# A change to a kernel

A Trainium2 kernel in raw Bass. Each change is traced through the code before it is run; then its result is given, and at the end why.

## The inputs

The reference program's inputs, by name, type and shape:

~~~text
L0_attn_hidden_states: float32 [16, 512, 128]
L0_attn_Wq: float32 [128, 128]
L0_attn_Wk: float32 [128, 128]
L0_attn_Wv: float32 [128, 128]
L0_attn_Wb: float32 [128, 16]
L0_attn_Wo: float32 [128, 128]
L0_attn_ln1: float32 [128]
L0_attn_ln2: float32 [128]
L0_attn_Wg: float32 [128, 512]
L0_attn_Wu: float32 [128, 512]
L0_attn_Wd: float32 [512, 128]
L0_ffn_weight_fp8: float32 [128, 128]
L0_ffn_bias: float32 [128]
L0_ffn_input_scale: float32 [1]
L0_ffn_weight_scale: float32 [1]
~~~

## The kernel

This version passes the check below. Parts that the changes do not touch are left out, as marked.

~~~python
from contextlib import ExitStack
import concourse.bass as bass
from concourse import mybir
P = 128
F32 = mybir.dt.float32
BF16 = mybir.dt.bfloat16
I32 = mybir.dt.int32
ALU = mybir.AluOpType
ACT = mybir.ActivationFunctionType
AX_X = mybir.AxisListType.X
RMS_EPS = 1e-6
LN_EPS = 1e-5
FP8_MAX = 448.0
FP8_MIN_NORMAL = 2.0 ** -6
EXPONENT_BITS = 0x7F800000
ROUND_TO_4_BITS = 1.5 * 2.0 ** 20
RSQRT_SEED = float(0x5F3759DF)
NEWTON_STEPS = 3
NORM_OPS = 4 + 3 * NEWTON_STEPS
NORM_SLOTS = (1, 2, 3, 4, 5, 7, 9, 10, 12, 13, 14, 15, 16)
EXPONENT_SLOT = 45
QUANT_OPS = 4
GATED_SLOTS = (36, 39)
PAIR_SLOT = 29
def build(nc, x, Wq, Wk, Wv, Wb, Wo, ln1, ln2, Wg, Wu, Wd, W8, bias, iscale, wscale, out):
    NB, S, D = x.shape
    H = Wb.shape[1]
    DK = D // H
    F = Wg.shape[1]
    FC = F // P
    PC = 2
    VC = FC - PC
    T = 32
    NSEG = S // T
    C = 4
    NCH = T // C
    SL = NB * H // P
    LB = P // H
    ST = SL * DK * DK
    TOK = NB * T
    J = TOK // P
    R = P // T
    HALF = T // 2
    SCAN_OPS = 3 + C
    SEG_OPS = NCH * SCAN_OPS
    PAIR_ROW = [0] * C
    for j in range(1, C):
        PAIR_ROW[j] = PAIR_ROW[j - 1] + (C - j) * SL
    PAIRS = PAIR_ROW[C - 1]
    SOLVE_OPS = 2 * (C - 1)
    QK = 2 * SL * T
    COL_X, COL_H, COL_Z, COL_R, COLS = (QK + i * J for i in range(5))
    LANE_DMAS = 16 * 3 * SL
    OUT_DMAS = 16 * 6
    assert D == P and F % P == 0 and SL * P == NB * H and TOK == 512 and FC == 4 and NCH == 8
    ctx = ExitStack()
    with ctx:
        def sb(name, shape, dt=F32):
            return ctx.enter_context(nc.sbuf_tensor(name, shape, dt))
        def psum(name):
            return ctx.enter_context(nc.psum_tensor(name, [P, 512], F32))
        def sem(name):
            return ctx.enter_context(nc.semaphore(name))
        wq, wk, wv, wo = (sb(n, [P, D]) for n in ("wq", "wk", "wv", "wo"))
        wb = sb("wb", [P, H])
        wg, wu = sb("wg", [P, F]), sb("wu", [P, F])
        wd = sb("wd", [P, FC, D])
        w8 = sb("w8", [P, D])
        w8t = sb("w8t", [P, D])
        w8part = [sb(f"w8part{i}", [P, D], BF16) for i in range(3)]
        ln1c, ln2c = sb("ln1c", [P, 1]), sb("ln2c", [P, 1])
        isc, wsc, isc_inv = sb("isc", [P, 1]), sb("wsc", [P, 1]), sb("isc_inv", [P, 1])
        bias_b = sb("bias_b", [P, D])
        ident, identh = sb("ident", [P, P]), sb("identh", [P, P], BF16)
        head_sum = sb("head_sum", [P, 2 * H])
        sumsq, rs = sb("sumsq", [P, COLS]), sb("rs", [P, COLS])
        nmean, nmean_rs = sb("nmean", [P, 2 * J]), sb("nmean_rs", [P, 2 * J])
        rs_qk = rs[:, 0:QK].rearrange("p (n s t) -> p n s t", n=2, s=SL)
        rs_x, rs_h, rs_z, rs_r = (rs[:, c:c + J] for c in (COL_X, COL_H, COL_Z, COL_R))
        xa = [sb(f"xa{p}", [P, J, D]) for p in range(2)]
        xx = sb("xx", [P, J, D], BF16)
        xn = sb("xn", [P, J, D])
        xT = sb("xT", [P, TOK])
        qkvT = sb("qkvT", [P, 3, TOK])
        betaT = sb("betaT", [H, TOK])
        sqT = sb("sqT", [P, 2, TOK])
        ssT = sb("ssT", [P, TOK])
# ... lines 88 to 97 left out
        qs_prod = [sb(f"qs_prod{i}", [P, DK, HALF * SL * DK]) for i in range(2)]
# ... lines 99 to 106 left out
        pool_gate = [sb(f"pool_gate{c}", [P, TOK]) for c in range(PC)]
        pool_up = [sb(f"pool_up{c}", [P, TOK]) for c in range(PC)]
        act = sb("act", [P, FC, TOK])
        zz = sb("zz", [P, 2, J, D], BF16)
        w1 = sb("w1", [P, J, D])
        xs = sb("xs", [P, TOK])
        magic = sb("magic", [P, TOK])
        xq = sb("xq", [P, J, D], BF16)
        xqT = sb("xqT", [P, TOK], BF16)
        w1b = sb("w1b", [P, J, D])
        rr = sb("rr", [P, 2, J, D], BF16)
        yout = sb("yout", [P, J, D])
        ps_x = psum("ps_x")
        ps_p = psum("ps_p")
        ps_g = [psum(f"ps_g{i}") for i in range(2)]
        gate_up_banks = (ps_g, (ps_x, ps_p))
        ps_h = psum("ps_h")
        ps_z = psum("ps_z")
        ps_q = ps_g[0][:, 0:TOK // 2].bitcast(BF16)
        ps_o = ps_p[:, 0:TOK // 2]
        outer_bank, scan_bank = psum("outer_bank"), psum("scan_bank")
        outer = outer_bank[:].rearrange("p (c e) -> p c e", c=C)
        WROWS = 2 * C
        w_at, nu_at, rad_at, newton_at = 0, WROWS * SL * DK, (WROWS + C) * SL * DK, (WROWS + C) * SL * DK + COLS
        assert newton_at + COLS <= 512
        w_chunks = scan_bank[:, w_at:nu_at].rearrange("p (t s k) -> p t s k", s=SL, k=DK)
        nu = scan_bank[:, nu_at:rad_at].rearrange("p (c s v) -> p c s v", s=SL, v=DK)
# ... lines 134 to 136 left out
        d_qkv = nc.dram_tensor("d_qkv", (3, NB, H, DK, T), F32, kind="Internal").ap()
        d_stat = nc.dram_tensor("d_stat", (3, NB, H, T), F32, kind="Internal").ap()
        d_o = nc.dram_tensor("d_o", (NB, H, DK, T), F32, kind="Internal").ap()
        qkv_w_in, w_in, w8_tr = sem("qkv_w_in"), sem("w_in"), sem("w8_tr")
        qkv_w_scaled, w_scaled = sem("qkv_w_scaled"), sem("w_scaled")
        const_ok, init_ok = sem("const_ok"), sem("init_ok")
        norm_ok = sem("norm_ok")
        x_in = [sem(f"x_in{p}") for p in range(2)]
        ssx_ok, xn_ok, xtr_ok, xT_ok = (sem(n) for n in ("ssx_ok", "xn_ok", "xtr_ok", "xT_ok"))
        proj_ok = sem("proj_ok")
        qkv_ok = sem("qkv_ok")
        sqT_ok, ssp_ok, ssT_ok = sem("sqT_ok"), sem("ssp_ok"), sem("ssT_ok")
# ... lines 149 to 155 left out
        qs_ok, osum_ok, o_ok = sem("qs_ok"), sem("osum_ok"), sem("o_ok")
        o_out, oT_in = sem("o_out"), sem("oT_in")
        xr_in = [sem(f"xr_in{p}") for p in range(2)]
        wo_ok, h_ok, ssh_ok, zx_ok = (sem(n) for n in ("wo_ok", "h_ok", "ssh_ok", "zx_ok"))
        y_ok, ytr_ok, yT_ok = (sem(n) for n in ("y_ok", "ytr_ok", "yT_ok"))
        gu_ok, silu_ok, act_ok = sem("gu_ok"), sem("silu_ok"), sem("act_ok")
        up_ok, pool_act_ok = sem("up_ok"), sem("pool_act_ok")
        wd_ok, zmean_ok, ssz_ok = (sem(n) for n in ("wd_ok", "zmean_ok", "ssz_ok"))
        w1_ok, xs_ok = sem("w1_ok"), sem("xs_ok")
        exp_ok, quant_ok = sem("exp_ok"), sem("quant_ok")
        xqtr_ok, xqT_ok, lin_ok, w1b_ok = (sem(n) for n in ("xqtr_ok", "xqT_ok", "lin_ok", "w1b_ok"))
        rmean_ok, ssr_ok = sem("rmean_ok"), sem("ssr_ok")
        yout_ok, y_stored = sem("yout_ok"), sem("y_stored")
        def wait(eng, s, value):
            if not isinstance(value, int) or value > 0:
                eng.wait_ge(s, value)
        def done(v):
            return max(0, min(v, NSEG)) if isinstance(v, int) else v
        FIRST, LAST = -4, NSEG + 4
        def is_first(s):
            return isinstance(s, int) and s == FIRST
        def every_iteration(eng, body, before={}):
            def peeled(s):
                if s in before:
                    before[s]()
                body(s, s % 2, s // 2, lambda d: 0 <= s + d < NSEG)
            for s in range(FIRST, LAST + 1):
                peeled(s)
# ... lines 184 to 188 left out
        QKV_WEIGHTS, WEIGHTS = 16 * len(qkv_loads), 16 * len(loads)
        @block.sync
        def _(sp):
            def load_x(dst, t0, signal):
                for r in range(R):
                    src = x.rearrange("(j r) t d -> r t j d", r=R)[r]
                    sp.dma_start(dst[r * T:(r + 1) * T, :, :], src[bass.ds(t0, T), :, :]).then_inc(signal, 16)
            def body(s, par, pair_of, has):
                def reg(value):
                    if not isinstance(value, int):
                        sp.compute_val(value)
                    return value
                t_in, t_out, t_res = (reg((s + d) * T) if has(d) else 0 for d in (4, -5, -1))
                a_xn, a_o, a_oout, a_wo, a_qkv, a_st, a_raw, a_out, a_rows, a_v, a_x, a_y, a_norm = (reg(v) for v in (
                    done(s + 3), done(s) * 2, done(s) * 16, done(s - 1), (s + 3) * 5, s + 3, (s + 2) * LANE_DMAS,
                    (s + 3) * OUT_DMAS, done(s + 2) * 3, done(s + 2), done(s - 2), done(s - 4), (s + 3) * NORM_OPS + 1))
                if has(4):
                    wait(sp, xn_ok, a_xn)
                    load_x(xa[par], t_in, x_in[par])
                if has(-1):
                    sp.wait_ge(o_ok, a_o)
                    sp.dma_start(d_o.rearrange("(sl b) h v t -> (b h) sl (v t)", sl=SL),
                                 o_lane[:].rearrange("p sl v t -> p sl (v t)")).then_inc(o_out, 16)
                if has(-1):
                    wait(sp, wo_ok, a_x)
                    wait(sp, zx_ok, a_x)
                    load_x(xr[1 - par], t_res, xr_in[1 - par])
                if has(-1):
                    sp.wait_ge(o_out, a_oout)
                    wait(sp, wo_ok, a_wo)
                    sp.dma_start(oT[:].rearrange("p (b t) -> p b t", b=NB),
                                 d_o.rearrange("b h v t -> (h v) b t")).then_inc(oT_in, 16)
                if has(2):
                    sp.wait_ge(qkv_ok, a_qkv)
                    wait(sp, raw_in, a_raw)
                    for n in range(3):
                        sp.dma_start(d_qkv[n].rearrange("b h d t -> (h d) b t"),
                                     qkvT[:, n, :].rearrange("p (b t) -> p b t", b=NB)).then_inc(qkv_out, 16)
                    sp.dma_start(d_stat[0].rearrange("b h t -> h b t"),
                                 betaT[:].rearrange("p (b t) -> p b t", b=NB)).then_inc(qkv_out, 16)
                if has(2):
                    sp.wait_ge(ssT_ok, a_st)
                    wait(sp, raw_in, a_raw)
                    for n in range(2):
                        row = P // 2 + n * 2 * H
                        sp.dma_start(d_stat[1 + n].rearrange("b h t -> h b t"),
                                     ssT[row:row + H, :].rearrange("p (b t) -> p b t", b=NB)).then_inc(qkv_out, 16)
                if has(2):
                    sp.wait_ge(qkv_out, a_out)
                    wait(sp, rows_ok, a_rows)
                    wait(sp, v_ok, a_v)
                    wait(sp, norm_ok, a_norm)
                    for sl in range(SL):
                        lanes = slice(sl * LB, (sl + 1) * LB)
                        sp.dma_start(sumsq[:, 0:QK].rearrange("p (n s t) -> p n s t", n=2, s=SL)[:, :, sl, :],
                                     d_stat[1:3, lanes].rearrange("n b h t -> (b h) n t")).then_inc(raw_in, 16)
                        sp.dma_start(beta[:, sl, :],
                                     d_stat[0, lanes].rearrange("b h t -> (b h) t")).then_inc(raw_in, 16)
                        sp.dma_start(raw[:, :, sl, :, :].rearrange("p n d t -> p n (d t)"),
                                     d_qkv[:, lanes].rearrange("n b h d t -> (b h) n (d t)")).then_inc(raw_in, 16)
                if has(-5):
                    sp.wait_ge(yout_ok, a_y)
                    for r in range(R):
                        dst = out.rearrange("(j r) t d -> r t j d", r=R)[r]
                        sp.dma_start(dst[bass.ds(t_out, T), :, :],
                                     yout[r * T:(r + 1) * T, :, :]).then_inc(y_stored, 16)
            def load(pairs, signal):
                for dst, src in pairs:
                    sp.dma_start(dst, src).then_inc(signal, 16)
# ... lines 258 to 261 left out
        def _(pe):
            mm = nc.tensor.matmul
            def transposes(dst, src, identity, signal):
                for j in range(J):
                    last = nc.tensor.transpose(dst[:, j * P:(j + 1) * P], src[:, j, :], identity[:])
                last.then_inc(signal, 1)
            def sum_read_out(n, half):
                pe.wait_ge(qs_ok, n * 2 + half + 1)
                wait(pe, o_ok, n * 2 + half)
                if half == 0:
                    wait(pe, act_ok, done(n - 1) * VC)
                for k in range(DK):
                    last = mm(ps_o, ident[:], qs_prod[half][:, k, :], start=(k == 0), stop=(k == DK - 1))
                last.then_inc(osum_ok, 1)
            def gate_up(n, c):
                if c == 0:
                    pe.wait_ge(yT_ok, n + 1)
                    wait(pe, act_ok, n * VC)
                    wait(pe, xqT_ok, done(n - 1))
                elif c == 1:
                    wait(pe, ssT_ok, done(n + 5))
                    wait(pe, o_ok, done(n + 2) * 2)
                else:
                    pe.wait_ge(silu_ok, n * FC + c - 1)
                    pe.wait_ge(up_ok, n * PC + c - 1)
                to_gate, to_up = gate_up_banks[c % 2]
                mm(to_gate[:], wg[:, c * P:(c + 1) * P], yT[:], start=True, stop=True)
                mm(to_up[:], wu[:, c * P:(c + 1) * P], yT[:], start=True, stop=True).then_inc(gu_ok, 1)
            def project(n, i):
                w = (wk, wq, wv, wb)[i]
                if i == 0:
                    pe.wait_ge(xT_ok, n + 1)
                    wait(pe, qkv_ok, n * 5)
                elif i >= 2:
                    pe.wait_ge(qkv_ok, n * 5 + i - 1)
                elif i == 1:
                    wait(pe, act_ok, done(n - 4) * VC)
                mm((ps_x, ps_p)[i % 2][0:w.shape[1], :], w[:], xT[:], start=True, stop=True).then_inc(proj_ok, 1)
            def add(dst, src, start):
                return mm(dst[:], ident[:], src[:].rearrange("p j d -> p (j d)"), start=start, stop=False)
            def attention_out(n):
                pe.wait_ge(oT_in, n * 16 + 16)
                for j in range(J):
                    last = mm(ps_h[:, j * P:(j + 1) * P], oT[:, j * P:(j + 1) * P], wo[:], start=False,
                              stop=(j == J - 1))
                last.then_inc(wo_ok, 1)
            def sum_heads(n):
                pe.wait_ge(sqT_ok, n + 1)
                pe.wait_ge(qkv_ok, n * 5 + 3)
                for i in range(2):
                    row = P // 2 + i * 2 * H
                    last = mm(ps_x[row:row + 2 * H, :], head_sum[:], sqT[:, i, :], start=True, stop=True)
                last.then_inc(ssp_ok, 1)
            def linear(n):
                pe.wait_ge(xqT_ok, n + 1)
                for j in range(J):
                    for i, w in enumerate(w8part):
                        last = mm(ps_h[:, j * P:(j + 1) * P], xqT[:, j * P:(j + 1) * P], w[:],
                                  start=False, stop=(j == J - 1 and i == 2))
                last.then_inc(lin_ok, 1)
            def down(n):
                pe.wait_ge(act_ok, n * VC + VC)
                pe.wait_ge(pool_act_ok, n * PC + PC)
                for j in range(J):
                    for c in range(FC):
                        last = mm(ps_z[:, j * P:(j + 1) * P], act[:, c, j * P:(j + 1) * P], wd[:, c, :],
                                  start=False, stop=(j == J - 1 and c == FC - 1))
                last.then_inc(wd_ok, 1)
            pe.wait_ge(const_ok, 8)
            pe.wait_ge(qkv_w_scaled, 4)
            def transpose_w8():
                pe.wait_ge(w_in, WEIGHTS)
                nc.tensor.transpose(ps_z[:, 0:P], w8[:], ident[:]).then_inc(w8_tr, 1)
            def body(s, par, pair_of, has):
                if has(2):
                    pe.wait_ge(xn_ok, s + 3)
                    wait(pe, qkv_ok, (s + 2) * 5)
                    wait(pe, ssT_ok, s + 2)
                    wait(pe, silu_ok, done(s - 2) * FC)
                    transposes(ps_x, xn, ident, xtr_ok)
                if has(-1):
                    sum_read_out(s - 1, 0)
                if has(2):
                    project(s + 2, 0)
                if has(2):
                    wait(pe, o_ok, max(2 * s - 1, 0) if isinstance(s, int) else 2 * s - 1)
                    project(s + 2, 1)
                if has(2):
                    project(s + 2, 2)
                if has(2):
                    project(s + 2, 3)
                if has(-1):
                    wait(pe, qkv_ok, done(s + 3) * 5 - 1)
                    sum_read_out(s - 1, 1)
                if has(2):
                    sum_heads(s + 2)
                if has(-4):
                    pe.wait_ge(quant_ok, (s - 4) * QUANT_OPS + QUANT_OPS)
                    wait(pe, silu_ok, done(s - 2) * FC)
                    wait(pe, xqT_ok, s - 4)
                    transposes(ps_q, xq, identh, xqtr_ok)
                if has(-2):
                    pe.wait_ge(y_ok, s - 1)
                    wait(pe, act_ok, (s - 2) * VC)
                    transposes(ps_g[1], y, ident, ytr_ok)
                if has(-2):
                    gate_up(s - 2, 0)
                    gate_up(s - 2, 1)
                if has(-2):
                    n = s - 2
                    pe.wait_ge(h_ok, n + 1)
                    pe.wait_ge(xr_in[par], pair_of * (16 * R))
                    wait(pe, w1_ok, n)
                    add(ps_z, xr[par], True)
                    add(ps_z, h, False).then_inc(zx_ok, 1)
# ... lines 377 to 379 left out
                if has(-1):
                    pe.wait_ge(xr_in[1 - par], (pair_of + par) * (16 * R))
                    wait(pe, yout_ok, done(s - 4))
                    wait(pe, h_ok, s - 1)
                    add(ps_h, xr[1 - par], True)
                if has(-1):
                    attention_out(s - 1)
                if has(-4):
                    pe.wait_ge(w1b_ok, s - 3)
                    wait(pe, h_ok, done(s))
                    wait(pe, yout_ok, s - 4)
                    add(ps_h, w1b, True)
                if has(-4):
                    linear(s - 4)
                if has(-2):
                    down(s - 2)
            every_iteration(pe, body, {-1: transpose_w8, 1: lambda: pe.wait_ge(w_scaled, 8)})
        @block.scalar
        def _(sc):
            activation = nc.scalar.activation
            RMS = float(D) ** -0.5
            def tiles(func, dst, src, accum=None, bias_of=None, scale_of=None, scale=1.0):
                for j in range(J):
                    more = {} if accum is None else {"accum_out": accum[:, j:j + 1]}
                    if bias_of is not None:
                        more["bias"] = bias_of[:, j:j + 1]
                    last = activation(dst[:, j, :], src[:, j, :], func,
                                      scale=scale if scale_of is None else scale_of[:, j:j + 1], **more)
                return last
            def copy_sums(n, half):
                sc.wait_ge(osum_ok, n * 2 + half + 1)
                if half == 0:
                    wait(sc, o_out, n * 16)
                t0 = half * HALF
                activation(o_lane[:, :, :, t0:t0 + HALF].rearrange("p s v t -> p t (s v)"),
                           ps_o.rearrange("p (t e) -> p t e", t=HALF), ACT.Copy).then_inc(o_ok, 1)
            def silu_gate(n, c):
                sc.wait_ge(gu_ok, n * FC + c + 1)
                from_gate, from_up = gate_up_banks[c % 2]
                if c < PC:
                    wait(sc, pool_act_ok, (n - 1) * PC + c + 1)
                    activation(pool_gate[c][:], from_gate[:], ACT.Silu).then_inc(silu_ok, 1)
                    activation(pool_up[c][:], from_up[:], ACT.Copy).then_inc(up_ok, 1)
                else:
                    wait(sc, act_ok, (n - 1) * VC + c + 1 - PC)
                    activation(gate[c % 2][:], from_gate[:], ACT.Silu).then_inc(silu_ok, 1)
            sc.wait_ge(init_ok, 3)
            def silu_projection(n, i):
                if i == 0:
                    wait(sc, qkv_out, n * OUT_DMAS)
                sc.wait_ge(proj_ok, n * 4 + i + 1)
                activation(qkvT[:, (1, 0, 2)[i], :], (ps_x, ps_p)[i % 2][:], ACT.Silu).then_inc(qkv_ok, 1)
            def body(s, par, pair_of, has):
                if has(2):
                    sc.wait_ge(xtr_ok, s + 3)
                    wait(sc, proj_ok, (s + 2) * 4)
                    activation(xT[:], ps_x[:], ACT.Copy).then_inc(xT_ok, 1)
                if has(2):
                    silu_projection(s + 2, 0)
                if has(-1):
                    copy_sums(s - 1, 0)
                if has(2):
                    silu_projection(s + 2, 1)
                if has(2):
                    sc.wait_ge(qkv_ok, (s + 2) * 5 + 2)
                    wait(sc, ssp_ok, s + 2)
                    activation(sqT[:].rearrange("p n t -> p (n t)"), qkvT[:, 0:2, :].rearrange("p n t -> p (n t)"),
                               ACT.Square).then_inc(sqT_ok, 1)
                if has(2):
                    silu_projection(s + 2, 2)
                if has(2):
                    sc.wait_ge(proj_ok, (s + 2) * 4 + 4)
                    activation(betaT[:], ps_p[0:H, :], ACT.Tanh, scale=0.5).then_inc(qkv_ok, 1)
                if has(1):
                    n = s + 1
                    sc.wait_ge(raw_in, (n + 1) * LANE_DMAS)
                    wait(sc, scan_ok, done(s) * SEG_OPS)
                    wait(sc, u_ok, done(s))
                    for sl in range(SL):
                        last = activation(wu_rows[1 - par][:, :, sl, DK:2 * DK],
                                          raw[:, 2, sl, :, :].rearrange("p d t -> p t d"), ACT.Copy, scale=-1.0)
                    last.then_inc(v_ok, 1)
                if has(2):
                    sc.wait_ge(qkv_ok, (s + 2) * 5 + 4)
                    activation(betaT[:], betaT[:], ACT.Copy, scale=0.5, bias=0.5).then_inc(qkv_ok, 1)
                if has(4):
                    wait(sc, norm_ok, (s + 3) * NORM_OPS + 1)
                    sc.wait_ge(x_in[par], (pair_of + 3) * (16 * R))
                    tiles(ACT.Square, xx, xa[par], accum=sumsq[:, COL_X:COL_X + J], scale=RMS).then_inc(ssx_ok, 1)
                if has(-2):
                    sc.wait_ge(norm_ok, (s + 4) * NORM_OPS)
                    wait(sc, ytr_ok, s - 2)
                    tiles(ACT.Copy, y, h, scale_of=rs_h).then_inc(y_ok, 1)
                if has(-4):
                    sc.wait_ge(xqtr_ok, s - 3)
                    wait(sc, lin_ok, s - 4)
                    activation(xqT[:], ps_q, ACT.Copy).then_inc(xqT_ok, 1)
                if has(-2):
                    sc.wait_ge(ytr_ok, s - 1)
                    wait(sc, gu_ok, (s - 2) * FC)
                    activation(yT[:], ps_g[1][:], ACT.Copy).then_inc(yT_ok, 1)
                if has(-1):
                    copy_sums(s - 1, 1)
                if has(2):
                    sc.wait_ge(ssp_ok, s + 3)
                    activation(ssT[P // 2:P, :], ps_x[P // 2:P, :], ACT.Copy).then_inc(ssT_ok, 1)
                if has(-3):
                    sc.wait_ge(norm_ok, (s + 4) * NORM_OPS)
                    wait(sc, w1b_ok, s - 3)
                    tiles(ACT.Identity, w1, tok_z, scale_of=rs_z, bias_of=nmean_rs[:, 0:J]).then_inc(w1_ok, 1)
                if has(-2):
                    silu_gate(s - 2, 0)
                if has(-2):
                    silu_gate(s - 2, 1)
                if has(-3):
                    sc.wait_ge(w1_ok, s - 2)
                    wait(sc, quant_ok, (s - 3) * QUANT_OPS)
                    activation(xs[:], w1[:].rearrange("p j d -> p (j d)"), ACT.Copy,
                               scale=isc_inv[:, 0:1]).then_inc(xs_ok, 1)
                if has(-5):
                    sc.wait_ge(norm_ok, (s + 4) * NORM_OPS)
                    wait(sc, y_stored, (s - 5) * 16 * R)
                    tiles(ACT.Identity, yout, tok_h, scale_of=rs_r, bias_of=nmean_rs[:, J:2 * J]).then_inc(yout_ok, 1)
                if has(-2):
                    silu_gate(s - 2, 2)
                if has(-2):
                    silu_gate(s - 2, 3)
                if has(-1):
                    sc.wait_ge(wo_ok, s)
                    wait(sc, y_ok, done(s - 1))
                    wait(sc, zx_ok, done(s - 1))
                    wait(sc, ssh_ok, s - 1)
                    activation(h[:], tok_h, ACT.Copy).then_inc(h_ok, 1)
                if has(-1):
                    sc.wait_ge(norm_ok, (s + 4) * NORM_OPS)
                    sc.wait_ge(h_ok, s)
                    tiles(ACT.Square, hh, h, accum=sumsq[:, COL_H:COL_H + J], scale=RMS).then_inc(ssh_ok, 1)
                if has(3):
                    sc.wait_ge(norm_ok, (s + 4) * NORM_OPS)
                    wait(sc, xtr_ok, s + 3)
                    tiles(ACT.Copy, xn, xa[1 - par], scale_of=rs_x).then_inc(xn_ok, 1)
                if has(-4):
                    sc.wait_ge(norm_ok, (s + 4) * NORM_OPS)
                    sc.wait_ge(lin_ok, s - 3)
                    tiles(ACT.Copy, rr[:, 0], tok_h, accum=nmean[:, J:2 * J], scale=-RMS / D).then_inc(rmean_ok, 1)
                if has(-4):
                    sc.wait_ge(rmean_ok, s - 3)
                    tiles(ACT.Square, rr[:, 1], tok_h, accum=sumsq[:, COL_R:COL_R + J],
                          bias_of=nmean[:, J:2 * J], scale=RMS).then_inc(ssr_ok, 1)
                if has(1):
                    n = s + 1
                    sc.wait_ge(solve_ok, (n + 1) * SOLVE_OPS)
                    activation(ws_prod[1 - par][:, :, :, :, DK], wu_rows[1 - par][:, :, :, DK:2 * DK],
                               ACT.Copy).then_inc(u_ok, 1)
                if has(-2):
                    sc.wait_ge(norm_ok, (s + 4) * NORM_OPS)
                    sc.wait_ge(wd_ok, s - 1)
                    tiles(ACT.Copy, zz[:, 0], tok_z, accum=nmean[:, 0:J], scale=-RMS / D).then_inc(zmean_ok, 1)
                if has(-2):
                    sc.wait_ge(zmean_ok, s - 1)
                    tiles(ACT.Square, zz[:, 1], tok_z, accum=sumsq[:, COL_Z:COL_Z + J],
                          bias_of=nmean[:, 0:J], scale=RMS).then_inc(ssz_ok, 1)
            every_iteration(sc, body, {3: lambda: sc.wait_ge(w_scaled, 8)})
        @block.gpsimd
        def _(pool):
            tt = nc.gpsimd.tensor_tensor
            for m in (ident, identh, head_sum):
                nc.gpsimd.memset(m[:], 0.0).then_inc(const_ok, 1)
            pool.wait_ge(const_ok, 3)
            for m in (ident, identh):
                nc.gpsimd.affine_select(out=m[:], in_=m[:], compare_op=ALU.not_equal, fill=1.0, base=0,
                                        pattern=[[-1, P]], channel_multiplier=1).then_inc(const_ok, 1)
            nc.gpsimd.memset(head_sum[:, 0:H], 1.0).then_inc(const_ok, 1)
            pool.wait_ge(const_ok, 6)
            nc.gpsimd.affine_select(out=head_sum[:, 0:H], in_=head_sum[:, 0:H], compare_op=ALU.is_ge, fill=0.0, base=0,
# ... lines 555 to 558 left out
            def per_token(r):
                return r.rearrange("p s t -> p t s").unsqueeze(3).broadcast_to([P, T, SL, DK])
            def scaled(dst, which, r):
                tt(dst[:, :, :, 0:DK], raw[:, which].rearrange("p s d t -> p t s d"), per_token(r),
                   ALU.mult).then_inc(rows_ok, 1)
            def prepare(n, par, s):
# ... lines 565 to 576 left out
                for j in range(C - 1):
                    rows = pair_prod[:, :, PAIR_ROW[j]:PAIR_ROW[j + 1], :]
                    tt(rows.rearrange("p c (i s) e -> p c i s e", s=SL), wc[:, :, j + 1:C, :, 0:DK],
                       kc[:, :, j:j + 1].broadcast_to([P, NCH, C - 1 - j, SL, DK]), ALU.mult).then_inc(pprod_ok, 1)
            def solve(n, par):
                wc = wu_rows[par][:].rearrange("p (c i) s e -> p c i s e", i=C)
                pool.wait_ge(pair_ok, n + 1)
                pool.wait_ge(v_ok, n + 1)
                for j in range(C - 1):
# ... lines 586 to 589 left out
                    tt(tmp, coef.unsqueeze(4).broadcast_to(shape), wc[:, :, j:j + 1].broadcast_to(shape),
                       ALU.mult).then_inc(solve_ok, 1)
                    pool.wait_ge(solve_ok, n * SOLVE_OPS + 2 * j + 1)
                    tt(wc[:, :, j + 1:C], wc[:, :, j + 1:C], tmp, ALU.subtract).then_inc(solve_ok, 1)
            def clip(n):
                pool.wait_ge(xs_ok, n + 1)
                nc.gpsimd.tensor_scalar(xs[:], xs[:], FP8_MAX, -FP8_MAX, ALU.min, ALU.max).then_inc(quant_ok, 1)
            def quantise(n):
                pool.wait_ge(exp_ok, n + 1)
                nc.gpsimd.tensor_scalar(magic[:], magic[:], FP8_MIN_NORMAL, ROUND_TO_4_BITS, ALU.max,
                                        ALU.mult).then_inc(quant_ok, 1)
                pool.wait_ge(quant_ok, n * QUANT_OPS + 2)
                tt(xs[:], xs[:], magic[:], ALU.add).then_inc(quant_ok, 1)
                pool.wait_ge(quant_ok, n * QUANT_OPS + 3)
                wait(pool, xqtr_ok, n)
                tt(xq[:].rearrange("p j d -> p (j d)"), xs[:], magic[:], ALU.subtract).then_inc(quant_ok, 1)
            def gated(n, c):
                pool.wait_ge(silu_ok, n * FC + c + 1)
                pool.wait_ge(up_ok, n * PC + c + 1)
                wait(pool, wd_ok, n)
                tt(act[:, c, :], pool_gate[c][:], pool_up[c][:], ALU.mult).then_inc(pool_act_ok, 1)
            def read_out(n, par, half):
                t0 = half * HALF
                pool.wait_ge(scan_ok, n * SEG_OPS + (half + 1) * (SEG_OPS // 2))
                pool.wait_ge(rows_ok, n * 3 + 3)
                wait(pool, osum_ok, n * 2 + half - 1)
                q = qn_rows[par][:, t0:t0 + HALF].unsqueeze(3).broadcast_to([P, HALF, SL, DK, DK])
                tt(qs_prod[half][:].rearrange("p k (t s v) -> p t s v k", s=SL, v=DK),
                   states[:, t0:t0 + HALF].rearrange("p t (s v k) -> p t s v k", s=SL, v=DK),
                   q, ALU.mult).then_inc(qs_ok, 1)
            def body(s, par, pair_of, has):
                if has(-1):
                    read_out(s - 1, 1 - par, 1)
                if has(-4):
                    quantise(s - 4)
                if has(-4):
                    n = s - 4
                    pool.wait_ge(w1_ok, n + 1)
                    wait(pool, lin_ok, n)
                    tt(w1b[:], w1[:], bias_b[:].unsqueeze(1).broadcast_to([P, J, D]), ALU.add).then_inc(w1b_ok, 1)
                if has(1):
                    prepare(s + 1, 1 - par, s)
                if has(1):
                    wait(pool, qs_ok, done(s) * 2)
                    scaled(qn_rows[1 - par], 0, rs_qk[:, 0])
                if has(-2):
                    gated(s - 2, 0)
                if has(-2):
                    gated(s - 2, 1)
                if has(-3):
                    clip(s - 3)
                if has(1):
                    solve(s + 1, 1 - par)
                if has(0):
                    read_out(s, par, 0)
            every_iteration(pool, body, {3: lambda: pool.wait_ge(w_in, WEIGHTS)})
        @block.vector
        def _(dve):
            V = nc.vector
# ... lines 649 to 651 left out
            def scale_qkv_weights():
                dve.wait_ge(qkv_w_in, QKV_WEIGHTS)
                for w in (wq, wk, wv, wb):
                    V.tensor_scalar(w[:], w[:], ln1c[:, 0:1], None, ALU.mult).then_inc(qkv_w_scaled, 1)
            def scale_weights():
                dve.wait_ge(w_in, WEIGHTS)
                for w in (wg, wu):
                    V.tensor_scalar(w[:], w[:], ln2c[:, 0:1], None, ALU.mult).then_inc(w_scaled, 1)
                V.reciprocal(isc_inv[:], isc[:]).then_inc(w_scaled, 1)
                dve.wait_ge(w8_tr, 1)
                V.tensor_scalar(w8t[:], ps_z[:, 0:P], wsc[:, 0:1], isc[:, 0:1], ALU.mult,
                                ALU.mult).then_inc(w_scaled, 1)
                dve.wait_ge(w_scaled, 4)
                V.tensor_copy(w8part[0][:], w8t[:]).then_inc(w_scaled, 1)
                dve.wait_ge(w_scaled, 5)
                V.tensor_tensor(w8t[:], w8t[:], w8part[0][:], ALU.subtract).then_inc(w_scaled, 1)
                dve.wait_ge(w_scaled, 6)
                V.tensor_copy(w8part[1][:], w8t[:]).then_inc(w_scaled, 1)
                dve.wait_ge(w_scaled, 7)
                V.tensor_tensor(w8part[2][:], w8t[:], w8part[1][:], ALU.subtract).then_inc(w_scaled, 1)
            dve.wait_ge(init_ok, 3)
            def body(s, par, pair_of, has):
                def norm(k):
                    if is_first(s):
                        return
                    base = (s + 3) * NORM_OPS
                    if k == 0:
                        wait(dve, raw_in, done(s + 2) * LANE_DMAS)
                        wait(dve, ssx_ok, done(s + 4))
                        wait(dve, ssh_ok, done(s - 1))
                        wait(dve, ssz_ok, done(s - 2))
                        wait(dve, ssr_ok, done(s - 4))
                        V.tensor_scalar(radicand[:, 0:COL_Z], sumsq[:, 0:COL_Z], RMS_EPS, None,
                                        ALU.add).then_inc(norm_ok, 1)
                        return
                    if k == 1:
# ... lines 688 to 710 left out
                def w_rows_in(pair):
                    if not has(0):
                        return
                    t0 = pair * WROWS
                    if pair == 0:
                        dve.wait_ge(u_ok, s + 1)
                    else:
                        dve.wait_ge(scan_ok, s * SEG_OPS + (2 * pair - 1) * SCAN_OPS + 1)
                    V.tensor_copy(w_chunks, wu_rows[par][:, t0:t0 + WROWS, :, 0:DK]).then_inc(w_chunks_ok, 1)
                def scan(c, k):
# ... lines 721 to 725 left out
                    if k == 0:
                        dve.wait_ge(w_chunks_ok, s * (NCH // 2) + c // 2 + 1)
                        state = states[:, (t0 - 1) % T, :].rearrange("p (s v k) -> p s v k", s=SL, v=DK)
                        V.tensor_tensor(
                            ws_prod[par][:, t0:t0 + C, :, :, 0:DK],
                            w_chunks[:, c % 2 * C:c % 2 * C + C].unsqueeze(3).broadcast_to([P, C, SL, DK, DK]),
                            state.unsqueeze(1).broadcast_to([P, C, SL, DK, DK]), ALU.mult).then_inc(scan_ok, 1)
                    elif k == 1:
                        V.tensor_reduce(nu, ws_prod[par][:, t0:t0 + C], AX_X, ALU.add).then_inc(scan_ok, 1)
                    elif k == 2:
                        V.tensor_tensor(outer.rearrange("p c (s v k) -> p c s v k", s=SL, v=DK),
                                        nu.unsqueeze(4).broadcast_to([P, C, SL, DK, DK]),
                                        kb_rows[par][:, t0:t0 + C].unsqueeze(3).broadcast_to([P, C, SL, DK, DK]),
                                        ALU.mult).then_inc(scan_ok, 1)
                    else:
                        i = k - 3
                        if i == 0 and c % (NCH // 2) == 0:
                            wait(dve, qs_ok, (s - 1) * 2 + c // (NCH // 2) + 1)
                        V.tensor_tensor(states[:, t0 + i, :], states[:, (t0 + i - 1) % T, :], outer[:, i, :],
                                        ALU.subtract).then_inc(scan_ok, 1)
                def exponents():
                    if not has(-3):
                        return
                    dve.wait_ge(quant_ok, (s - 3) * QUANT_OPS + 1)
                    V.tensor_scalar(magic[:].bitcast(I32), xs[:].bitcast(I32), EXPONENT_BITS, None,
                                    ALU.bitwise_and).then_inc(exp_ok, 1)
                def gated(c):
                    if not has(-2):
                        return
                    n = s - 2
                    dve.wait_ge(silu_ok, n * FC + c + 1)
                    if c == PC:
                        wait(dve, wd_ok, n)
                    V.tensor_tensor(act[:, c, :], gate[c % 2][:], gate_up_banks[c % 2][1][:],
                                    ALU.mult).then_inc(act_ok, 1)
                def pair_sums():
                    if not has(1):
                        return
                    n = s + 1
                    dve.wait_ge(pprod_ok, (n + 1) * (C - 1))
                    wait(dve, solve_ok, n * SOLVE_OPS)
                    V.tensor_reduce(pair[:], pair_prod[:], AX_X, ALU.add).then_inc(pair_ok, 1)
# ... lines 768 to 783 left out
_INS = ["L0_attn_hidden_states", "L0_attn_Wq", "L0_attn_Wk", "L0_attn_Wv", "L0_attn_Wb", "L0_attn_Wo", "L0_attn_ln1",
        "L0_attn_ln2", "L0_attn_Wg", "L0_attn_Wu", "L0_attn_Wd", "L0_ffn_weight_fp8", "L0_ffn_bias",
        "L0_ffn_input_scale", "L0_ffn_weight_scale"]
def kernel(**inputs):
# ... lines 788 to 793 left out
    for name in _INS:
        a = _np.ascontiguousarray(inputs[name])
        arrays[f"in_{name}"] = a
        args.append(nc.dram_tensor(f"in_{name}", a.shape, _mybir.dt.from_np(a.dtype), kind="ExternalInput").ap())
    shape = inputs[_INS[0]].shape
    result = nc.dram_tensor("out_0", shape, _mybir.dt.float32, kind="ExternalOutput").ap()
# ... lines 800 to 803 left out
~~~

## The check

Each version is built for the chip and then run in the instruction-level simulator with its race detector on. The run must end, and the outputs must be finite and agree with the reference within bounds. A version can fail by a data race, a semaphore race, a deadlock, NaN or inf, wrong values, a read of memory that it has not written, or a refusal by the build. The simulator fills memory that was never written with NaN and refuses most reads of bytes that still belong to an earlier tile.

## Change 1, to the kernel above

~~~diff
--- before.py
+++ after.py
@@ -12,8 +12,10 @@
 LN_EPS = 1e-5
 FP8_MAX = 448.0
 FP8_MIN_NORMAL = 2.0 ** -6
+FP8_MAX_POWER = 2.0 ** 8
 EXPONENT_BITS = 0x7F800000
-ROUND_TO_4_BITS = 1.5 * 2.0 ** 20
+ROUND = 2.0 ** 20
+HALF_MORE = 0x00400000
 RSQRT_SEED = float(0x5F3759DF)
 NEWTON_STEPS = 3
 NORM_OPS = 4 + 3 * NEWTON_STEPS
@@ -69,7 +71,8 @@
         w8t = sb("w8t", [P, D])
         w8part = [sb(f"w8part{i}", [P, D], BF16) for i in range(3)]
         ln1c, ln2c = sb("ln1c", [P, 1]), sb("ln2c", [P, 1])
-        isc, wsc, isc_inv = sb("isc", [P, 1]), sb("wsc", [P, 1]), sb("isc_inv", [P, 1])
+        isc, wsc = sb("isc", [P, 1]), sb("wsc", [P, 1])
+        isc_inv, isc_round = sb("isc_inv", [P, 1]), sb("isc_round", [P, 1])
         bias_b = sb("bias_b", [P, D])
         ident, identh = sb("ident", [P, P]), sb("identh", [P, P], BF16)
         head_sum = sb("head_sum", [P, 2 * H])
@@ -110,7 +113,7 @@
         zz = sb("zz", [P, 2, J, D], BF16)
         w1 = sb("w1", [P, J, D])
         xs = sb("xs", [P, TOK])
-        magic = sb("magic", [P, TOK])
+        xs_round, magic = sb("xs_round", [P, TOK]), sb("magic", [P, TOK])
         xq = sb("xq", [P, J, D], BF16)
         xqT = sb("xqT", [P, TOK], BF16)
         w1b = sb("w1b", [P, J, D])
@@ -124,6 +127,7 @@
         ps_z = psum("ps_z")
         ps_q = ps_g[0][:, 0:TOK // 2].bitcast(BF16)
         ps_o = ps_p[:, 0:TOK // 2]
+        projection_banks = (ps_x, ps_g[0], ps_g[1], ps_x)
         outer_bank, scan_bank = psum("outer_bank"), psum("scan_bank")
         outer = outer_bank[:].rearrange("p (c e) -> p c e", c=C)
         WROWS = 2 * C
@@ -161,7 +165,7 @@
         gu_ok, silu_ok, act_ok = sem("gu_ok"), sem("silu_ok"), sem("act_ok")
         up_ok, pool_act_ok = sem("up_ok"), sem("pool_act_ok")
         wd_ok, zmean_ok, ssz_ok = (sem(n) for n in ("wd_ok", "zmean_ok", "ssz_ok"))
-        w1_ok, xs_ok = sem("w1_ok"), sem("xs_ok")
+        w1_ok, xs_ok, xr_ok = sem("w1_ok"), sem("xs_ok"), sem("xr_ok")
         exp_ok, quant_ok = sem("exp_ok"), sem("quant_ok")
         xqtr_ok, xqT_ok, lin_ok, w1b_ok = (sem(n) for n in ("xqtr_ok", "xqT_ok", "lin_ok", "w1b_ok"))
         rmean_ok, ssr_ok = sem("rmean_ok"), sem("ssr_ok")
@@ -279,6 +283,7 @@
                     wait(pe, act_ok, n * VC)
                     wait(pe, xqT_ok, done(n - 1))
                 elif c == 1:
+                    wait(pe, qkv_ok, done(n + 5) * 5 - 1)
                     wait(pe, ssT_ok, done(n + 5))
                     wait(pe, o_ok, done(n + 2) * 2)
                 else:
@@ -291,12 +296,12 @@
                 w = (wk, wq, wv, wb)[i]
                 if i == 0:
                     pe.wait_ge(xT_ok, n + 1)
-                    wait(pe, qkv_ok, n * 5)
-                elif i >= 2:
-                    pe.wait_ge(qkv_ok, n * 5 + i - 1)
-                elif i == 1:
+                elif i < 3:
+                    wait(pe, silu_ok, done(n - 4) * FC)
                     wait(pe, act_ok, done(n - 4) * VC)
-                mm((ps_x, ps_p)[i % 2][0:w.shape[1], :], w[:], xT[:], start=True, stop=True).then_inc(proj_ok, 1)
+                else:
+                    pe.wait_ge(qkv_ok, n * 5 + 1)
+                mm(projection_banks[i][0:w.shape[1], :], w[:], xT[:], start=True, stop=True).then_inc(proj_ok, 1)
             def add(dst, src, start):
                 return mm(dst[:], ident[:], src[:].rearrange("p j d -> p (j d)"), start=start, stop=False)
             def attention_out(n):
@@ -307,7 +312,7 @@
                 last.then_inc(wo_ok, 1)
             def sum_heads(n):
                 pe.wait_ge(sqT_ok, n + 1)
-                pe.wait_ge(qkv_ok, n * 5 + 3)
+                pe.wait_ge(qkv_ok, n * 5 + 1)
                 for i in range(2):
                     row = P // 2 + i * 2 * H
                     last = mm(ps_x[row:row + 2 * H, :], head_sum[:], sqT[:, i, :], start=True, stop=True)
@@ -339,30 +344,25 @@
                     wait(pe, ssT_ok, s + 2)
                     wait(pe, silu_ok, done(s - 2) * FC)
                     transposes(ps_x, xn, ident, xtr_ok)
+                if has(2):
+                    for i in range(4):
+                        project(s + 2, i)
                 if has(-1):
                     sum_read_out(s - 1, 0)
                 if has(2):
-                    project(s + 2, 0)
-                if has(2):
-                    wait(pe, o_ok, max(2 * s - 1, 0) if isinstance(s, int) else 2 * s - 1)
-                    project(s + 2, 1)
-                if has(2):
-                    project(s + 2, 2)
-                if has(2):
-                    project(s + 2, 3)
-                if has(-1):
-                    wait(pe, qkv_ok, done(s + 3) * 5 - 1)
+                    sum_heads(s + 2)
+                if has(-1):
                     sum_read_out(s - 1, 1)
-                if has(2):
-                    sum_heads(s + 2)
                 if has(-4):
                     pe.wait_ge(quant_ok, (s - 4) * QUANT_OPS + QUANT_OPS)
                     wait(pe, silu_ok, done(s - 2) * FC)
+                    wait(pe, qkv_ok, done(s + 3) * 5 - 3)
                     wait(pe, xqT_ok, s - 4)
                     transposes(ps_q, xq, identh, xqtr_ok)
                 if has(-2):
                     pe.wait_ge(y_ok, s - 1)
                     wait(pe, act_ok, (s - 2) * VC)
+                    wait(pe, qkv_ok, done(s + 3) * 5 - 2)
                     transposes(ps_g[1], y, ident, ytr_ok)
                 if has(-2):
                     gate_up(s - 2, 0)
@@ -393,7 +393,7 @@
                     linear(s - 4)
                 if has(-2):
                     down(s - 2)
-            every_iteration(pe, body, {-1: transpose_w8, 1: lambda: pe.wait_ge(w_scaled, 8)})
+            every_iteration(pe, body, {-1: transpose_w8, 1: lambda: pe.wait_ge(w_scaled, 9)})
         @block.scalar
         def _(sc):
             activation = nc.scalar.activation
@@ -428,7 +428,7 @@
                 if i == 0:
                     wait(sc, qkv_out, n * OUT_DMAS)
                 sc.wait_ge(proj_ok, n * 4 + i + 1)
-                activation(qkvT[:, (1, 0, 2)[i], :], (ps_x, ps_p)[i % 2][:], ACT.Silu).then_inc(qkv_ok, 1)
+                activation(qkvT[:, (1, 0, 2)[i], :], projection_banks[i][:], ACT.Silu).then_inc(qkv_ok, 1)
             def body(s, par, pair_of, has):
                 if has(2):
                     sc.wait_ge(xtr_ok, s + 3)
@@ -436,20 +436,18 @@
                     activation(xT[:], ps_x[:], ACT.Copy).then_inc(xT_ok, 1)
                 if has(2):
                     silu_projection(s + 2, 0)
-                if has(-1):
-                    copy_sums(s - 1, 0)
                 if has(2):
                     silu_projection(s + 2, 1)
+                if has(2):
+                    silu_projection(s + 2, 2)
                 if has(2):
                     sc.wait_ge(qkv_ok, (s + 2) * 5 + 2)
                     wait(sc, ssp_ok, s + 2)
                     activation(sqT[:].rearrange("p n t -> p (n t)"), qkvT[:, 0:2, :].rearrange("p n t -> p (n t)"),
                                ACT.Square).then_inc(sqT_ok, 1)
                 if has(2):
-                    silu_projection(s + 2, 2)
-                if has(2):
                     sc.wait_ge(proj_ok, (s + 2) * 4 + 4)
-                    activation(betaT[:], ps_p[0:H, :], ACT.Tanh, scale=0.5).then_inc(qkv_ok, 1)
+                    activation(betaT[:], projection_banks[3][0:H, :], ACT.Tanh, scale=0.5).then_inc(qkv_ok, 1)
                 if has(1):
                     n = s + 1
                     sc.wait_ge(raw_in, (n + 1) * LANE_DMAS)
@@ -459,9 +457,14 @@
                         last = activation(wu_rows[1 - par][:, :, sl, DK:2 * DK],
                                           raw[:, 2, sl, :, :].rearrange("p d t -> p t d"), ACT.Copy, scale=-1.0)
                     last.then_inc(v_ok, 1)
+                if has(-1):
+                    copy_sums(s - 1, 0)
                 if has(2):
                     sc.wait_ge(qkv_ok, (s + 2) * 5 + 4)
                     activation(betaT[:], betaT[:], ACT.Copy, scale=0.5, bias=0.5).then_inc(qkv_ok, 1)
+                if has(2):
+                    sc.wait_ge(ssp_ok, s + 3)
+                    activation(ssT[P // 2:P, :], ps_x[P // 2:P, :], ACT.Copy).then_inc(ssT_ok, 1)
                 if has(4):
                     wait(sc, norm_ok, (s + 3) * NORM_OPS + 1)
                     sc.wait_ge(x_in[par], (pair_of + 3) * (16 * R))
@@ -480,9 +483,6 @@
                     activation(yT[:], ps_g[1][:], ACT.Copy).then_inc(yT_ok, 1)
                 if has(-1):
                     copy_sums(s - 1, 1)
-                if has(2):
-                    sc.wait_ge(ssp_ok, s + 3)
-                    activation(ssT[P // 2:P, :], ps_x[P // 2:P, :], ACT.Copy).then_inc(ssT_ok, 1)
                 if has(-3):
                     sc.wait_ge(norm_ok, (s + 4) * NORM_OPS)
                     wait(sc, w1b_ok, s - 3)
@@ -496,12 +496,18 @@
                     wait(sc, quant_ok, (s - 3) * QUANT_OPS)
                     activation(xs[:], w1[:].rearrange("p j d -> p (j d)"), ACT.Copy,
                                scale=isc_inv[:, 0:1]).then_inc(xs_ok, 1)
+                    activation(xs_round[:], w1[:].rearrange("p j d -> p (j d)"), ACT.Copy,
+                               scale=isc_round[:, 0:1]).then_inc(xr_ok, 1)
                 if has(-5):
                     sc.wait_ge(norm_ok, (s + 4) * NORM_OPS)
                     wait(sc, y_stored, (s - 5) * 16 * R)
                     tiles(ACT.Identity, yout, tok_h, scale_of=rs_r, bias_of=nmean_rs[:, J:2 * J]).then_inc(yout_ok, 1)
                 if has(-2):
                     silu_gate(s - 2, 2)
+                if has(3):
+                    sc.wait_ge(norm_ok, (s + 4) * NORM_OPS)
+                    wait(sc, xtr_ok, s + 3)
+                    tiles(ACT.Copy, xn, xa[1 - par], scale_of=rs_x).then_inc(xn_ok, 1)
                 if has(-2):
                     silu_gate(s - 2, 3)
                 if has(-1):
@@ -514,10 +520,6 @@
                     sc.wait_ge(norm_ok, (s + 4) * NORM_OPS)
                     sc.wait_ge(h_ok, s)
                     tiles(ACT.Square, hh, h, accum=sumsq[:, COL_H:COL_H + J], scale=RMS).then_inc(ssh_ok, 1)
-                if has(3):
-                    sc.wait_ge(norm_ok, (s + 4) * NORM_OPS)
-                    wait(sc, xtr_ok, s + 3)
-                    tiles(ACT.Copy, xn, xa[1 - par], scale_of=rs_x).then_inc(xn_ok, 1)
                 if has(-4):
                     sc.wait_ge(norm_ok, (s + 4) * NORM_OPS)
                     sc.wait_ge(lin_ok, s - 3)
@@ -539,7 +541,7 @@
                     sc.wait_ge(zmean_ok, s - 1)
                     tiles(ACT.Square, zz[:, 1], tok_z, accum=sumsq[:, COL_Z:COL_Z + J],
                           bias_of=nmean[:, 0:J], scale=RMS).then_inc(ssz_ok, 1)
-            every_iteration(sc, body, {3: lambda: sc.wait_ge(w_scaled, 8)})
+            every_iteration(sc, body, {3: lambda: sc.wait_ge(w_scaled, 9)})
         @block.gpsimd
         def _(pool):
             tt = nc.gpsimd.tensor_tensor
@@ -596,8 +598,8 @@
                 nc.gpsimd.tensor_scalar(xs[:], xs[:], FP8_MAX, -FP8_MAX, ALU.min, ALU.max).then_inc(quant_ok, 1)
             def quantise(n):
                 pool.wait_ge(exp_ok, n + 1)
-                nc.gpsimd.tensor_scalar(magic[:], magic[:], FP8_MIN_NORMAL, ROUND_TO_4_BITS, ALU.max,
-                                        ALU.mult).then_inc(quant_ok, 1)
+                nc.gpsimd.tensor_scalar(magic[:], magic[:], FP8_MIN_NORMAL * 1.5 * ROUND, FP8_MAX_POWER * 1.5 * ROUND,
+                                        ALU.max, ALU.min).then_inc(quant_ok, 1)
                 pool.wait_ge(quant_ok, n * QUANT_OPS + 2)
                 tt(xs[:], xs[:], magic[:], ALU.add).then_inc(quant_ok, 1)
                 pool.wait_ge(quant_ok, n * QUANT_OPS + 3)
@@ -658,16 +660,18 @@
                 for w in (wg, wu):
                     V.tensor_scalar(w[:], w[:], ln2c[:, 0:1], None, ALU.mult).then_inc(w_scaled, 1)
                 V.reciprocal(isc_inv[:], isc[:]).then_inc(w_scaled, 1)
+                dve.wait_ge(w_scaled, 3)
+                V.tensor_scalar(isc_round[:], isc_inv[:], ROUND, None, ALU.mult).then_inc(w_scaled, 1)
                 dve.wait_ge(w8_tr, 1)
                 V.tensor_scalar(w8t[:], ps_z[:, 0:P], wsc[:, 0:1], isc[:, 0:1], ALU.mult,
                                 ALU.mult).then_inc(w_scaled, 1)
-                dve.wait_ge(w_scaled, 4)
+                dve.wait_ge(w_scaled, 5)
                 V.tensor_copy(w8part[0][:], w8t[:]).then_inc(w_scaled, 1)
-                dve.wait_ge(w_scaled, 5)
+                dve.wait_ge(w_scaled, 6)
                 V.tensor_tensor(w8t[:], w8t[:], w8part[0][:], ALU.subtract).then_inc(w_scaled, 1)
-                dve.wait_ge(w_scaled, 6)
+                dve.wait_ge(w_scaled, 7)
                 V.tensor_copy(w8part[1][:], w8t[:]).then_inc(w_scaled, 1)
-                dve.wait_ge(w_scaled, 7)
+                dve.wait_ge(w_scaled, 8)
                 V.tensor_tensor(w8part[2][:], w8t[:], w8part[1][:], ALU.subtract).then_inc(w_scaled, 1)
             dve.wait_ge(init_ok, 3)
             def body(s, par, pair_of, has):
@@ -746,9 +750,10 @@
                 def exponents():
                     if not has(-3):
                         return
-                    dve.wait_ge(quant_ok, (s - 3) * QUANT_OPS + 1)
-                    V.tensor_scalar(magic[:].bitcast(I32), xs[:].bitcast(I32), EXPONENT_BITS, None,
-                                    ALU.bitwise_and).then_inc(exp_ok, 1)
+                    dve.wait_ge(xr_ok, s - 2)
+                    wait(dve, quant_ok, (s - 3) * QUANT_OPS)
+                    V.tensor_scalar(magic[:].bitcast(I32), xs_round[:].bitcast(I32), EXPONENT_BITS, HALF_MORE,
+                                    ALU.bitwise_and, ALU.bitwise_or).then_inc(exp_ok, 1)
                 def gated(c):
                     if not has(-2):
                         return
~~~

### Trace

1. The hunks in diff order.
- Constants: `ROUND_TO_4_BITS` goes; `FP8_MAX_POWER`, `ROUND` and `HALF_MORE` come.
- New SBUF: `isc_round` [P,1] and `xs_round` [P,512], about 2 KiB per partition. New semaphore: `xr_ok`.
- `projection_banks = (ps_x, ps_g[0], ps_g[1], ps_x)` replaces the ps_x/ps_p alternation.
- PE `gate_up` c==1 gains a qkv_ok wait. `project` and `sum_heads` get new waits. The PE body projects 0..3 in one run, and `sum_heads` moves between the two read-out sums. The ps_q and y transposes gain qkv_ok waits.
- Scalar: `copy_sums(s-1,0)` moves later, and silu_projection 2 and the ssT copy move earlier. Tanh reads ps_x. `xs_round` is written, and the xn scaling moves before silu_gate 3.
- The w_scaled waits go from 8 to 9. `quantise` changes to max/min.
- DVE makes `isc_round`, and `exponents` reads `xs_round`.

2. Are the w_scaled counts right? wg and wu give 2, reciprocal 3, isc_round 4, w8t 5, w8part[0] 6, subtract 7, w8part[1] 8, w8part[2] 9. `isc_round` waits for 3, its producer. The later waits of 5, 6, 7 and 8 each name the preceding writer. PE (before s=1) and Scalar (before s=3) wait for 9. The first `xs_round` is at s=3, so `isc_round` is written by then.

3. Is the rounding constant the same? Old: max(2^e, 2^-6) * 1.5 * 2^20, from the clipped value. New: w1 * (isc_inv * 2^20) has exponent e+20, since a power-of-two scale keeps the mantissa. The AND keeps 2^(e+20), and the OR of 0x00400000 sets the top mantissa bit, giving 1.5 * 2^(e+20). The clamps are 1.5*2^14 and 1.5*2^28. A clipped 448 has exponent 8, so the upper clamp gives what clipping gave. Zero becomes a subnormal and is raised to the floor. Both clamps are exact in fp32. Two bitwise ops on int32 views stay in raw-bit mode, where the Trainium skill's page on DVE scalar operands says an immediate is a raw pattern. Values agree.

4. Is the quantise chain ordered? For n=s-3, Scalar waits for quant_ok n*4, writes xs, then writes xs_round and raises xr_ok to n+1 = s-2. DVE waits for xr_ok s-2 and quant_ok n*4, so the previous pool reads of magic are over. Could xs_round be overwritten while DVE reads segment n-1? quant_ok n*4 includes quantise(n-1), which waited for exp_ok n, raised by that DVE read. Could the pool add xs before clip lands? `quantise` waits for n*4+2, and clip's increment plus the magic op's increment are both needed for that. The clip write and the DVE read now touch different buffers. At n=0 the waits are 0 and xr_ok 1. At the last segment the same formula holds.

5. ps_x in PE at iteration s, with n=s+2. The transposes wait for silu_ok done(s-2)*4, qkv_ok n*5 and ssT_ok n, so the gate, Tanh and ssT reads of earlier rounds are finished. `project` 0 waits for xT_ok n+1, the copy out. `project` 3 writes rows 0:H after qkv_ok n*5+1, which is silu 0, the only reader since. qkv_ok is raised by Scalar alone and in order, so no other increment can stand in. For s=-2 (n=0): qkv_ok 0 is skipped, then 1 is required. For s=10: 60, then 61.

6. `sum_heads` waits only for qkv_ok n*5+1 and sqT_ok. Does it collide with Tanh, which reads `projection_banks[3][0:H, :]`, also ps_x? sqT precedes Tanh on Scalar, so they may overlap. The asserts give NB=16, H=8*SL and SL*DK=16. `row = P // 2 + i * 2 * H` starts at 64, and all its writes stay in partitions 64..127. H need only fit quadrant 0: with the 32-row starts that matmul tiling needs, H=16. Tanh reads quadrant 0, while the sums write quadrants 2 and 3. The PSUM page says different quadrants of one bank may be accessed together. The bytes are disjoint too, and start=True clears only written quadrants. Closed on that rule, though it is a narrower margin than before.

7. Who next writes ps_x? gate_up(s-2,1) waits for `done(n + 5) * 5 - 1`, i.e. (s+2)*5+4, which is Tanh, and for ssT_ok s+3. For s=-2..1 gate_up does not run, but the next transposes wait for qkv_ok n*5. At the tail, done clamps to NSEG, and NSEG*5-1 has been reached.

8. ps_g[0] and ps_g[1] as projection banks. Before `project` 1 and 2, silu_ok done(s-2)*4 covers the gate reads of segment s-3, and act_ok done(s-2)*2 covers DVE's read of the up bank at c=2. The up copy at c=0 was awaited earlier on PE through up_ok. The ps_q read was covered by gate_up(s-3,0)'s xqT_ok done(s-4), and the yT read by its yT_ok. After the projections, ps_q waits for `done(s + 3) * 5 - 3` = (s+2)*5+2, silu 1 of ps_g[0]. The y transposes wait for (s+2)*5+3, silu 2 of ps_g[1]. Both counts match the Scalar order 0, 1, 2, Tanh, beta.

9. Removed waits on ps_p: the o_ok wait before `project` 1 and the qkv_ok wait before sum_read_out 1 guarded the q and beta projections in ps_p. None is left there. Read-out half 0 waits for act_ok done(s-2)*2, half 1 waits for o_ok 2s-1, and gate_up 1 waits for o_ok 2*done(s).

10. Does the new order lock up? Take s=5. PE: transposes, project 0..3 (needs silu 0), sum 0, sum_heads (needs sqT), sum 1 (needs copy_sums 0). Scalar: xT, silu 0..2, sqT, Tanh, v copy, copy_sums 0, beta, ssT, and later copy_sums 1. The v copy needs raw_in of segment 6, issued by SP in iteration 4, and scan_ok of segments up to 4, whose qs_ok needs refer to earlier read-outs. copy_sums 0 needs PE sum 0, which needs qs_ok 9 from the pool's iteration 4. ssT needs sum_heads, issued before sum 1. No cycle. xn before silu_gate 3 needs norm_ok, already awaited for y in that body, and xtr_ok 8, already signalled on PE. At s=-3, xn has no y before it, but its norm wait depends only on the printed ssx and raw_in, and the raw_in count there is 0, so that wait is skipped.

11. SBUF reuse. xn is overwritten only after xtr_ok s+3. Moving its reads of rs_x and xa earlier only shortens them. ssT and qkvT writes follow silu 0's wait for qkv_out n*96, which includes the ssT stores. sqT reads planes 0 and 1 after n*5+2, and its write follows ssp_ok s+2. copy_sums 0 keeps its o_out wait.

12. Left-out parts of body, norm, prepare, scan, solve and kernel, and PE lines 377 to 379, are not judged. PSUM keeps eight tensors. The SBUF total cannot be formed, and growth is about 2 KiB.

13. Forecast: no fault met. The riskiest new access is Tanh's read of ps_x[0:H] beside `sum_heads`. The line `row = P // 2 + i * 2 * H` closes it by placing the writes in other quadrants. The expected outcome is a pass, with a bank-level conflict report as the main remaining doubt.

Verdict before the run: it passes the check (chance of passing: 84 in 100).

### Result

The version passed the check.

## Why change 1 passed

A near version failed with a data race:

~~~text
PsumBankConflict: PSUM bank conflict (core 0): Activation READ(ps_p) and the earlier PE WRITE(ps_p) both use PSUM bank 1, partitions 0-31, and nothing orders them: the earlier instruction is PE instruction #57 and engine Activation is only synchronized with PE instructions through #47.
Prior Instruction I-802 :  PE Matmult out=[dt.float32@ps_p_set+256:[[512, 128], [1, 256]]] in=[dt.float32@qs_prod1_set+1792:[[2048, 128], [1, 256]], dt.float32@ident_set:[[128, 128], [1, 128]]] start_tensor_calc=False stop_tensor_calc=True tile_size=(128, 128) tile_position=(0, 0)  update:S[osum_ok]++1
[cut]
~~~

From that version to this one (the hunks that bear on the fault; 2 others are left out):

~~~diff
--- before.py
+++ after.py
@@ -127,5 +127,5 @@
         ps_z = psum("ps_z")
         ps_q = ps_g[0][:, 0:TOK // 2].bitcast(BF16)
-        ps_o = [ps_p[:, half * TOK // 2:(half + 1) * TOK // 2] for half in range(2)]
+        ps_o = ps_p[:, 0:TOK // 2]
         projection_banks = (ps_x, ps_g[0], ps_g[1], ps_x)
         outer_bank, scan_bank = psum("outer_bank"), psum("scan_bank")
@@ -272,8 +272,9 @@
             def sum_read_out(n, half):
                 pe.wait_ge(qs_ok, n * 2 + half + 1)
-                wait(pe, o_ok, n * 2)
-                wait(pe, act_ok, done(n - 1) * VC)
+                wait(pe, o_ok, n * 2 + half)
+                if half == 0:
+                    wait(pe, act_ok, done(n - 1) * VC)
                 for k in range(DK):
-                    last = mm(ps_o[half], ident[:], qs_prod[half][:, k, :], start=(k == 0), stop=(k == DK - 1))
+                    last = mm(ps_o, ident[:], qs_prod[half][:, k, :], start=(k == 0), stop=(k == DK - 1))
                 last.then_inc(osum_ok, 1)
             def gate_up(n, c):
~~~

The easiest place to break is `ps_p`, where both read-out halves go. Change 1 removes PE's `wait(pe, o_ok, max(2 * s - 1, 0) ...)` before `project(s + 2, 1)`. It also moves `copy_sums(s - 1, 0)` behind the v copy. What still keeps half 1's matmuls off half 0's copy is `wait(pe, o_ok, n * 2 + half)`: with n = s-1 and half = 1 it asks for 2s-1, the completion of that copy.

The near version asked only for `n * 2` in both halves and relied on separate columns, `ps_o[half]`. Its message shows an Activation read of `ps_p` against I-802, a PE write at `ps_p_set+256` from `qs_prod1`, which is half 1. Activation was synchronized through PE #47. With DK = 8, two `sum_heads` matmuls and eight of half 1 lead from #47 to #57, so #47 is likely half 0's last matmul and the reader likely `copy_sums` of half 0.

The rule, in the message and on the Trainium skill's PSUM page, is that two engines must be ordered per bank and quadrant; disjoint columns do not help. The new `sum_heads` beside Tanh in `ps_x` is unordered too, but it writes from partition 64 up, while Tanh reads `0:H`.

The trace in hindsight. The forecast was right. Step 9 decided it: "half 1 waits for o_ok 2s-1" is exactly the order that the near version lacks, although the step gives it one clause and names no bank rule. Step 6 closed the other unordered pair by quadrants, recounted with H = 16: writes in 64..127, Tanh in 0..15. Step 10's "depends only on the printed ssx and raw_in" rests partly on the left-out lines of `norm`, and step 12's SBUF total stays unformed. The pass settles, for the simulator, the deadlock and bank-conflict doubts; the simulator run settles nothing about the chip.

To carry over. When a change moves PSUM reads and matmuls or drops a wait between them, check for each bank and quadrant that the next matmul waits for the last copy out; separate columns of one bank give no protection, separate quadrants do.
